# A change to a kernel

A Trainium2 kernel in raw Bass. Each change is traced through the code before it is run; then its result is given, and at the end why.

## The inputs

From the reference program:

~~~python
kernel_name = 'mk_decoder_preln_d2_seqx_r8_7fca3c'
~~~

The reference program's inputs, by name, type and shape:

~~~text
x: float32 [4, 256, 128]
ctx_1024: float32 [4, 256, 128]
mask_BxS2_ik0: int32 [4, 256]
L0_attn_wq: float32 [128, 128]
L0_attn_wk: float32 [128, 128]
L0_attn_wv: float32 [128, 128]
L0_xattn_Wq: float32 [128, 128]
L0_xattn_Wk: float32 [128, 128]
L0_xattn_Wv: float32 [128, 128]
L0_xattn_Wo: float32 [128, 128]
L0_xattn_W_bias: float32 [256, 256]
L0_ffn_w_gate: float32 [8, 128]
L0_ffn_w_in: float32 [8, 512, 128]
L0_ffn_w_out: float32 [8, 128, 512]
L1_attn_Wq: float32 [128, 128]
L1_attn_bq: float32 [128]
L1_attn_Wk: float32 [128, 128]
L1_attn_bk: float32 [128]
L1_attn_Wv: float32 [128, 128]
L1_attn_bv: float32 [128]
L1_attn_Wo: float32 [128, 128]
L1_attn_bo: float32 [128]
L1_xattn_WQ: float32 [128, 128]
L1_xattn_WK: float32 [128, 128]
L1_xattn_WV: float32 [128, 128]
L1_xattn_WO: float32 [128, 128]
L1_ffn_Wg: float32 [4, 128, 4]
L1_ffn_bg: float32 [4, 4]
L1_ffn_W1: float32 [4, 128, 512]
L1_ffn_b1: float32 [4, 512]
L1_ffn_W2: float32 [4, 512, 128]
L1_ffn_b2: float32 [4, 128]
~~~

## The kernel

This version passes the check below. Parts that the changes do not touch are left out, as marked.

~~~python
import concourse.bass as bass
from concourse import mybir
from contextlib import ExitStack
B, T, D = 4, 256, 128
H, DH = 16, 8
P = 128
NT = B * T // P
TPB = T // P
HALF = B * T // 2
HPG = 4
G = H // HPG
QUAD = P // HPG
MAXROW = 3 * DH
E0, F0 = 8, 512
E1, F1, R1 = 4, 512, 4
FC = F1 // P
LN_EPS, Z_EPS = 1e-5, 1e-6
class OwnOrder:
    def __init__(self, engine, semaphore):
        self.engine, self.semaphore, self.base, self.n = engine, semaphore, 0, 0
    def mark(self, instruction):
        instruction.then_inc(self.semaphore, 1)
        self.n += 1
    def wait(self):
        self.engine.wait_ge(self.semaphore, self.base + self.n)
    def step(self, instruction):
        self.mark(instruction)
        self.wait()
    def loop(self, i, per):
        self.outer, self.per = self.base + self.n, per
        self.base, self.n = i * per + self.outer, 0
    def end(self, count):
        assert self.n == self.per, self.n
        self.base, self.n = self.outer + count * self.per, 0
def decoder_kernel(nc, w, out, stop=99):
    f32, f32r, bf16 = mybir.dt.float32, mybir.dt.float32r, mybir.dt.bfloat16
    ALU, ACT, AX = mybir.AluOpType, mybir.ActivationFunctionType, mybir.AxisListType
    ds = bass.ds
    ctx = ExitStack()
    with ctx:
        def sb(name, shape, dt=f32):
            return ctx.enter_context(nc.sbuf_tensor(name, shape, dt))
        def sem(name):
            return ctx.enter_context(nc.semaphore(name))
        x = sb("x", [P, NT, D])
        ident = sb("ident", [P, P])
        identb = sb("identb", [P, P], bf16)
        trib = sb("trib", [P, 2, TPB, T], bf16)
        one_row = sb("one_row", [P, 1])
        sincos = sb("sincos", [P, TPB, 2])
        diag = sb("diag", [P, P])
        diag_h = sb("diag_h", [P, H])
        tie0 = sb("tie0", [P, E0, E0])
        tie1 = sb("tie1", [P, E1, E1])
        wgate0 = sb("wgate0", [P, E0])
        wi0 = sb("wi0", [P, E0, F0 // P, D])
        wo0 = sb("wo0", [P, E0, F0 // P, D])
        wqkv1 = sb("wqkv1", [P, 3, D])
        bqkv1 = sb("bqkv1", [P, 3, D])
        wo1 = sb("wo1", [P, D])
        bo1 = sb("bo1", [P, D])
        wx1 = sb("wx1", [P, 2, D])
        mask_i = sb("mask_i", [P, NT], mybir.dt.int32)
        wg1 = sb("wg1", [P, R1, E1])
        bg1 = sb("bg1", [P, R1, E1])
        b1 = sb("b1", [P, E1, FC])
        b2 = sb("b2", [P, E1])
        selr = sb("selr", [P, 2, G, 2, P], f32r)
        mean_w = sb("mean_w", [P, P])
        halfs = sb("halfs", [P, NT])
        v1_tok = sb("v1_tok", [P, NT, D])
        k1hi = sb("k1hi", [P, B * T], f32r)
        k1lo = sb("k1lo", [P, B * T], f32r)
        maskf = sb("maskf", [P, NT])
        early = ExitStack()
        def sb_early(name, shape, dt=f32):
            return early.enter_context(nc.sbuf_tensor(name, shape, dt))
        rope = sb_early("rope", [P, 2, T])
        w0 = sb_early("w0", [P, 5, D])
        ctxT = sb_early("ctxT", [P, B * T])
        wctx = sb_early("wctx", [P, 4, D])
        wx0 = sb_early("wx0", [P, 2, D])
        wbiasT = sb_early("wbiasT", [P, TPB, T])
        expbT = sb_early("expbT", [P, TPB, T])
        ek = sb_early("ek", [P, TPB, B, D])
        ekv = sb_early("ekv", [P, TPB, B, D])
        v_tok = sb_early("v_tok", [P, NT, D])
# ... lines 88 to 98 left out
        xn = sb("xn", [P, NT, D])
        xnT = sb("xnT", [P, B * T])
        big = sb("big", [P, 8192])
        bigr = sb("bigr", [P, 8192], f32r)
        ps = ctx.enter_context(nc.psum_tensor("ps", [P, 8, 512], f32))
        w1f = wo0[:, 0:E1, :, :].rearrange("p e c d -> p e (c d)")
        w2f = wi0[:, 0:E1, :, :]
        sel = big[:, 4096:6144].rearrange("p (a g i m) -> p a g i m", a=2, g=G, i=2)
        qt1 = big[:, 0:2048].rearrange("p (a n) -> p a n", a=2)
        qt2 = big[:, 2048:4096].rearrange("p (a n) -> p a n", a=2)
        qhi = bigr[:, 0:2048].rearrange("p (a n) -> p a n", a=2)
        qlo = bigr[:, 2048:4096].rearrange("p (a n) -> p a n", a=2)
        qs = sb("qs", [P, G, T], f32r)
# ... lines 112 to 119 left out
        eq = big[:, 0:1024]
# ... lines 121 to 141 left out
        vmean = sb("vmean", [P, B, D])
# ... lines 143 to 153 left out
        sel_e = sb("sel_e", [2 * E1, E1, P])
        oNT = sb("oNT", [P, TPB, P])
        rs = sb("rs", [P, TPB, H])
        S = {}
        def s(name):
            if name not in S:
                S[name] = sem(name)
            return S[name]
        LAYERS = ("at0", "xa0", "ff0", "at1", "xa1", "ff1")
        block = ctx.enter_context(nc.Block())
        def wait(engine, semaphore, value):
            if not isinstance(value, int) or value > 0:
                engine.wait_ge(semaphore, value)
        def there(b):
            return not isinstance(b, int) or b >= 0
        def pipelined(engine, step):
            def batch(b, first, follow):
                for k in range(H):
                    if not first:
                        step(H + k, b - 1, follow)
                    step(k, b, follow)
            for k in range(H // 2 - 1, H):
                step(k, -1, True)
            batch(0, True, True)
            with engine.Fori(1, B - 1) as b:
                batch(b, False, True)
            batch(B - 1, False, False)
            for k in range(H, 2 * H):
                step(k, B - 1, None)
        @block.sync
        def _(sp):
            def load(name, dst, src):
                sp.dma_start(dst, src).then_inc(s("ld_" + name), 16)
            load("x", x[:, :, :], w["x"].rearrange("(n p) d -> p n d", p=P))
            load("ident", ident[:, :], w["ident"])
            load("ctx", ctxT[:, :], w["ctxT"])
            load("ctx", wctx[:, :, :], w["wctx"])
            load("w0", w0[:, :, :], w["w0"])
            load("rope", rope[:, :, :], w["rope"])
            load("sel", sel, w["sel"])
            load("sel", one_row[:, :], w["one_row"])
            load("xa0", wx0[:, :, :], w["wx0"])
            load("xa0", wbiasT[:, :, :], w["wbiasT"])
            load("ff0", wi0[:, :, :, :], w["wi0"])
            load("ff0", wo0[:, :, :, :], w["wo0"])
            load("gate0", wgate0[:, :], w["wgate0"])
            load("gate0", tie0[:, :, :], w["tie0"].partition_broadcast(P))
            load("at1", wqkv1[:, :, :], w["wqkv1"])
            load("at1", bqkv1[:, :, :], w["bqkv1"].partition_broadcast(P))
            load("at1", wo1[:, :], w["wo1"])
            load("at1", bo1[:, :], w["bo1"].partition_broadcast(P))
            load("at1", sincos[:, :, :], w["sincos"])
            load("at1", diag[:, :], w["diag"])
            load("at1", diag_h[:, :], w["diag_h"])
            load("xa1", wx1[:, :, :], w["wx1"])
            load("xa1", trib[:, :, :, :], w["tri"])
            load("xa1", identb[:, :], w["identb"])
            load("xa1", mask_i[:, :], w["mask"])
            load("ff1", wg1[:, :, :], w["wg1"])
            load("ff1", bg1[:, :, :], w["bg1"].partition_broadcast(P))
            load("ff1", b1[:, :, :], w["b1"])
            load("ff1", b2[:, :], w["b2"])
            load("ff1", tie1[:, :, :], w["tie1"].partition_broadcast(P))
            load("ff1", sel_e[:, :, :], w["sel_e"])
            def attention_keys(L):
                def keys(b, g):
                    if g % 2 == 0:
                        sp.wait_ge(s(L + "_ksev"), 1 + 2 * b + g // 2 + 1)
                        sp.sem_inc(s("keys_stacked"), 1)
                    sp.wait_ge(s(L + "_s"), H * b + HPG * g + HPG)
                    for j in range(HPG):
                        rows = slice(QUAD * j, QUAD * j + QUAD)
                        sp.dma_start(km[rows, HPG * g + j, :].bitcast(f32), ks[rows, g, :].bitcast(f32)
                                     ).then_inc(s(L + "_km%d" % g), 16)
                for g in range(G):
                    keys(0, g)
                with sp.Fori(1, B) as b:
                    for g in range(G):
                        keys(b, g)
            attention_keys("at0")
            sp.wait_ge(s("we_pe"), E0)
            load("w1", w1f, w["w1"])
            load("w1", w2f, w["w2"])
# ... lines 237 to 241 left out
            if stop < 5:
                for n, c in (("ff0", 2), ("gate0", 2), ("at1", 7), ("xa1", 4), ("ff1", 6), ("w1", 2), ("xa0", 2), ("ctx", 2)):
                    sp.wait_ge(s("ld_" + n), 16 * c)
        @block.gpsimd
        def _(pool):
# ... lines 247 to 253 left out
            pool.wait_ge(s("const"), 5)
            pool.memset(vaug[:, :, :, DH:DH + 1], 1.0).then_inc(s("const"), 1)
            pool.wait_ge(s("const"), 6)
            def layernorm(L):
                pool.wait_ge(s("ln_mv"), NT * (LAYERS.index(L) + 1))
                own.step(pool.tensor_scalar(vare[:, :], mv[:, :, 1], LN_EPS, None, ALU.add))
                pool.tensor_tensor(rstd[:, :], vare[:, :], halfs[:, :], ALU.pow).then_inc(s("ln_rstd"), 1)
            def attention_values(L, vals):
                with pool.Fori(0, B) as b:
                    for g in range(G):
                        pool.wait_ge(s(L + "_pv"), G * b + g + 1)
                        pool.tensor_copy(vaug[:, :, HPG * g:HPG * g + HPG, 0:DH],
                                         vals[:, ds(TPB * b, TPB), HPG * DH * g:HPG * DH * (g + 1)]
                                         .rearrange("p k (h d) -> p k h d", d=DH)).then_inc(s(L + "_vaug"), 1)
            layernorm("at0")
            for u in range(4):
                qk, hf = u % 2, u // 2
                c = slice(hf * HALF, hf * HALF + HALF)
                pool.wait_ge(s("at0_rot"), 2 * (u + 1))
                pool.tensor_tensor(qt1[:, qk, c], qt1[:, qk, c], qt2[:, qk, c], ALU.add).then_inc(s("at0_sum"), 1)
                pool.wait_ge(s("at0_hi"), u + 1)
                pool.tensor_tensor(qlo[:, qk, c], qt1[:, qk, c], qhi[:, qk, c].bitcast(f32), ALU.subtract
                                   ).then_inc(s("at0_lo"), 1)
            pool.wait_ge(s("at0_vev"), 2)
            attention_values("at0", v_tok)
            pool.wait_ge(s("ctx_ek"), 1)
            pool.tensor_tensor(ekv[:, :, :, :], ek[:, :, :, :], ekv[:, :, :, :], ALU.mult).then_inc(s("ctx_ekv"), 1)
            if stop == 0:
                return
# ... lines 283 to 288 left out
            own.mark(pool.tensor_copy(w2hi[:, :, :, :], w2f))
            own.wait()
            own.mark(pool.tensor_tensor(w1lo[:, :, :], w1f, w1hi[:, :, :].bitcast(f32), ALU.subtract))
            pool.tensor_tensor(w2lo[:, :, :, :], w2f, w2hi[:, :, :, :].bitcast(f32), ALU.subtract).then_inc(s("w1split"), 1)
# ... lines 293 to 322 left out
            def round_(r):
                for u in range(2 * E1):
# ... lines 325 to 327 left out
                    pool.wait_ge(s("ff1_pad"), 2 + U)
                    pool.tensor_tensor(cur[:, c], cur[:, c], yw[:, u % 2, :], ALU.add).then_inc(s("ff1_pad"), 1)
            with pool.Fori(0, R1) as r:
                round_(r)
        @block.scalar
        def _(act):
# ... lines 334 to 338 left out
            act.sem_inc(s("ff1_gel"), 4)
            act.sem_inc(s("ff1_ctev"), 1)
            act.sem_inc(s("ff1_cwb"), 1)
            def evacuate_xnT(L):
                for hf in range(2):
                    act.wait_ge(s("ln_xT"), 2 * LAYERS.index(L) + hf + 1)
                    act.activation(xnT[:, hf * HALF:hf * HALF + HALF], ps[:, 6 + hf, :], ACT.Copy
                                   ).then_inc(s(L + "_xnT"), 1)
            for n in range(NT):
                b, jt = n // TPB, n % TPB
                act.wait_ge(s("ctx_pe"), n + 1)
                act.activation(ek[:, jt, b, :], ps[:, n, 0:D], ACT.Copy)
                act.activation(ekv[:, jt, b, :], ps[:, n, D:2 * D], ACT.Copy)
                act.activation(v1_tok[:, n, :], ps[:, n, 2 * D:3 * D], ACT.Copy).then_inc(s("ctx_ev"), 1)
            for hf in range(2):
                act.wait_ge(s("ctx_pe"), NT + hf + 1)
                act.activation(k1hi[:, hf * HALF:hf * HALF + HALF], ps[:, hf, :], ACT.Copy).then_inc(s("ctx_ev"), 1)
            evacuate_xnT("at0")
            for hf in range(2):
                act.wait_ge(s("at0_v"), hf + 1)
                act.activation(v_tok[:, 4 * hf:4 * hf + 4, :], ps[:, 4 + hf, :].rearrange("p (n d) -> p n d", d=D),
                               ACT.Copy).then_inc(s("at0_vev"), 1)
            for u in range(4):
                qk, hf = u % 2, u // 2
                c = slice(hf * HALF, hf * HALF + HALF)
                act.wait_ge(s("at0_sum"), u + 1)
                act.activation(qhi[:, qk, c], qt1[:, qk, c], ACT.Copy).then_inc(s("at0_hi"), 1)
            act.wait_ge(s("ctx_kd"), 1)
            act.activation(ek[:, :, :, :], ek[:, :, :, :], ACT.Exp).then_inc(s("ctx_ek"), 1)
            act.wait_ge(s("ctx_bd"), 1)
            act.activation(expbT[:, :, :], expbT[:, :, :], ACT.Exp).then_inc(s("ctx_ek"), 1)
            def attention(L, causal):
                def stacked_keys(b, gg):
                    act.wait_ge(s(L + "_kstk"), 2 * b + gg + 1)
                    for g in (2 * gg, 2 * gg + 1):
                        wait(act, s(L + "_km%d" % g), 16 * HPG * b)
                    act.activation(ks[:, 2 * gg:2 * gg + 2, :], ps[:, 7, :].rearrange("p (g t) -> p g t", g=2),
                                   ACT.Identity, bias=one_row[:, :]).then_inc(s(L + "_ksev"), 1)
                def stacked_queries(b, gg):
                    act.wait_ge(s(L + "_qstk"), 2 * b + gg + 1)
                    act.activation(qs[:, 2 * gg:2 * gg + 2, :], ps[:, 6, :].rearrange("p (g t) -> p g t", g=2),
                                   ACT.Copy).then_inc(s(L + "_qsev"), 1)
                def step(k, b, follow):
                    if 7 <= k < H + 7:
                        h = k - 7
                        if there(b):
                            act.wait_ge(s(L + "_s"), H + H * b + h + 1)
                            if h % HPG == 0:
                                act.wait_ge(s(L + "_pv"), G + G * b + h // HPG - 1)
                            act.activation(prob[:, h % 8, :, :], ps[:, 2 + h % 2, :].rearrange("p (k t) -> p k t", k=TPB),
                                           ACT.Exp, scale=DH ** -0.5).then_inc(s(L + "_exp"), 1)
                    if k == 7 and there(b):
                        stacked_queries(b, 1)
                    if k == 15 and follow:
                        stacked_queries(b + 1, 0)
                    if k in (8, 15) and follow:
                        stacked_keys(b + 1, int(k == 15))
                    if k in (17, 25) and there(b):
                        gg = k // 8 - 2
                        act.wait_ge(s(L + "_pv"), G + G * b + 2 * gg + 2)
                        act.activation(oT[:, 2 * gg:2 * gg + 2, :], ps[:, 4, :].rearrange("p (g t) -> p g t", g=2),
                                       ACT.Copy).then_inc(s(L + "_oT"), 1)
                    if causal and k == 29 and there(b):
                        act.wait_ge(s(L + "_onT"), b + 1)
                        act.activation(oNT[:, :, :], ps[:, 7, 0:TPB * P].rearrange("p (t n) -> p t n", t=TPB),
                                       ACT.Copy).then_inc(s(L + "_onTev"), 1)
                pipelined(act, step)
            attention("at0", False)
            for k in range(2):
                act.wait_ge(s("we_pe"), 4 * (k + 1))
                act.activation(we0[:, 4 * k:4 * k + 4, :], ps[:, 4 + k, :].rearrange("p (e d) -> p e d", d=D),
                               ACT.Copy).then_inc(s("we_ev"), 1)
            if stop == 0:
                return
            evacuate_xnT("xa0")
            for hf in range(2):
                act.wait_ge(s("xa0_q"), hf + 1)
                act.activation(eq[:, hf * HALF:hf * HALF + HALF], ps[:, 0, :], ACT.Exp, scale=-1.0
                               ).then_inc(s("xa0_eq"), 1)
            if stop == 1:
                return
            evacuate_xnT("ff0")
            act.wait_ge(s("ff0_dif"), 1)
# ... lines 422 to 425 left out
            for b in range(B):
                act.wait_ge(s("at1_sub"), b + 1)
                act.activation(qkv[:, b % 2, :, 0:2 * D], qkv[:, b % 2, :, 0:2 * D], ACT.Exp).then_inc(s("at1_ex"), 1)
                if b >= 1:
                    act.wait_ge(s("at1_aT"), b)
# ... lines 431 to 445 left out
            def spread_weights(U, u):
                act.wait_ge(s("ff1_bcd"), U + 1)
                act.activation(cwb[:, u % 8, :], ps[:, 6, :], ACT.Copy).then_inc(s("ff1_cwb"), 1)
# ... lines 449 to 455 left out
            def gate_tanh(Hf):
                act.wait_ge(s("ff1_dif"), Hf + 1)
                act.activation(dif[:, 0:4 * E1], dif[:, 0:4 * E1], ACT.Tanh).then_inc(s("ff1_th"), 1)
            def gate_rows(Hf, hf):
                act.wait_ge(s("ff1_ct"), Hf + 1)
                act.activation(cwT[:, hf, :], ps[0:2 * E1, 7, :], ACT.Copy).then_inc(s("ff1_ctev"), 1)
# ... lines 462 to 483 left out
        def _(dve):
# ... lines 485 to 490 left out
                dve.sem_inc(s(L + "_res"), TPB)
            dve.sem_inc(s("ff1_glo"), 4)
            dve.sem_inc(s("ff1_cmb"), 2)
            def layernorm(L):
                own.wait()
                for n in range(NT):
                    own.mark(v.bn_stats(stats[:, n, :], x[:, n, :]))
                own.wait()
                for n in range(NT):
                    v.bn_aggr(mv[:, n, :], stats[:, n, :]).then_inc(s("ln_mv"), 1)
                dve.wait_ge(s("ln_rstd"), LAYERS.index(L) + 1)
                for n in range(NT):
                    v.tensor_scalar(xn[:, n, :], x[:, n, :], mv[:, n, 0:1], rstd[:, n:n + 1], ALU.subtract, ALU.mult
                                    ).then_inc(s(L + "_xn"), 1)
            dve.wait_ge(s("ld_x"), 16)
            dve.wait_ge(s("ld_sel"), 32)
            own.mark(v.tensor_copy(selr[:, :, :, :, :], sel))
            layernorm("at0")
            dve.wait_ge(s("ctx_ev"), NT)
            m01, m23, mk = (big[:, n * 256:n * 256 + 256].rearrange("p (k d) -> p k d", k=TPB) for n in (16, 17, 18))
            own.mark(v.tensor_tensor(m01, ek[:, :, 0, :], ek[:, :, 1, :], ALU.max))
            own.mark(v.tensor_tensor(m23, ek[:, :, 2, :], ek[:, :, 3, :], ALU.max))
            own.wait()
            own.step(v.tensor_tensor(mk, m01, m23, ALU.max))
            for k in range(TPB):
                last = v.tensor_tensor(ek[:, k, :, :], ek[:, k, :, :], mk[:, k:k + 1, :].broadcast_to([P, B, D]),
                                       ALU.subtract)
            last.then_inc(s("ctx_kd"), 1)
            dve.wait_ge(s("ctx_ev"), NT + 2)
            for hf in range(2):
                c = slice(hf * HALF, hf * HALF + HALF)
                v.tensor_tensor(k1lo[:, c], ps[:, hf, :], k1hi[:, c].bitcast(f32), ALU.subtract).then_inc(s("ctx_lo"), 1)
            dve.wait_ge(s("ctx_vm"), 1)
            v.tensor_copy(vmean[:, :, :], ps[:, 2, :].rearrange("p (b d) -> p b d", b=B)).then_inc(s("ctx_lo"), 1)
            dve.wait_ge(s("ld_rope"), 16)
            for u in range(4):
                qk, hf = u % 2, u // 2
                c = slice(hf * HALF, hf * HALF + HALF)
                for part_, dst in ((0, qt1), (1, qt2)):
                    dve.wait_ge(s("at0_qk"), 2 * u + part_ + 1)
                    v.tensor_tensor(dst[:, qk, c].rearrange("p (b t) -> p b t", b=2),
                                    ps[:, 2 * qk + part_, :].rearrange("p (b t) -> p b t", b=2),
                                    rope[:, part_:part_ + 1, :].broadcast_to([P, 2, T]), ALU.mult
                                    ).then_inc(s("at0_rot"), 1)
            dve.wait_ge(s("ld_xa0"), 32)
            v.tensor_tensor(expbT[:, :, :], wbiasT[:, :, :], wbiasT[:, :, :], ALU.subtract).then_inc(s("ctx_bd"), 1)
            def attention(L, causal):
                def step(k, b, follow):
                    if not there(b):
# ... lines 540 to 579 left out
                dve.wait_ge(s(L + "_res"), TPB * B + TPB)
            dve.wait_ge(s("const"), 6)
            attention("at0", False)
            def finish():
                own.wait()
                dve.sem_inc(s("final"), 2)
            if stop == 0:
                return finish()
            layernorm("xa0")
            for hf in range(2):
                c = slice(hf * HALF, hf * HALF + HALF)
                dve.wait_ge(s("xa0_eq"), hf + 1)
# ... lines 592 to 596 left out
                xb = x[:, 4 * hf:4 * hf + 4, :]
                v.tensor_tensor(xb, xb, ps[:, 3, :].rearrange("p (n d) -> p n d", d=D), ALU.add).then_inc(s("xa0_res"), 1)
            dve.wait_ge(s("xa0_res"), 2)
            if stop == 1:
# ... lines 601 to 715 left out
            def split_cur(hf):
                c = slice(hf * HALF, hf * HALF + HALF)
                own.step(v.tensor_copy(xhi[:, c], cur[:, c]))
                v.tensor_tensor(xlo[:, c], cur[:, c], xhi[:, c].bitcast(f32), ALU.subtract).then_inc(s("ff1_xs"), 1)
            def gate_a(Hf, r):
                dve.wait_ge(s("ff1_lg"), Hf + 1)
                gates_before(ps[:, 7, 0:4 * E1].rearrange("p (n e) -> p n e", e=E1),
                             bg1[:, ds(r, 1), :].broadcast_to([P, 4, E1]), tie1[:, :, :], 4, E1
                             ).then_inc(s("ff1_dif"), 1)
# ... lines 725 to 779 left out
            for hf in range(2):
                dve.wait_ge(s("fin_T"), hf + 1)
                xb = x[:, 4 * hf:4 * hf + 4, :]
                v.tensor_tensor(xb, xb, ps[:, hf, :].rearrange("p (n d) -> p n d", d=D), ALU.add).then_inc(s("final"), 1)
        @block.tensor
        def _(pe):
# ... lines 786 to 789 left out
            def transpose_xn(L):
                for n in range(NT):
                    pe.wait_ge(s(L + "_xn"), n + 1)
                    last = pe.transpose(ps[:, 6 + n // 4, (n % 4) * P:(n % 4) * P + P], xn[:, n, :], ident[:, :])
                    if n % 4 == 3:
                        last.then_inc(s("ln_xT"), 1)
            pe.wait_ge(s("ld_ctx"), 32)
            for n in range(NT):
                pe.matmul(ps[:, n, 0:3 * D], ctxT[:, n * P:n * P + P], wctx[:, 0:3, :], start=True, stop=True
                          ).then_inc(s("ctx_pe"), 1)
            for hf in range(2):
                pe.wait_ge(s("ctx_ev"), hf + 1)
                pe.matmul(ps[:, hf, :], wctx[:, 3, :], ctxT[:, hf * HALF:hf * HALF + HALF], start=True, stop=True
                          ).then_inc(s("ctx_pe"), 1)
            pe.wait_ge(s("const"), 5)
            pe.wait_ge(s("ctx_ev"), NT)
            for b in range(B):
                for k in range(TPB):
                    last = pe.matmul(ps[:, 2, b * D:b * D + D], mean_w[:, :], v1_tok[:, TPB * b + k, :],
                                     start=(k == 0), stop=(k == TPB - 1))
            last.then_inc(s("ctx_vm"), 1)
            pe.wait_ge(s("ld_ident"), 16)
            transpose_xn("at0")
            pe.wait_ge(s("ld_w0"), 16)
            pe.wait_ge(s("ctx_lo"), 3)
            for hf in range(2):
                pe.wait_ge(s("at0_xnT"), hf + 1)
                c = slice(hf * HALF, hf * HALF + HALF)
                for k in range(4):
                    if hf:
                        pe.wait_ge(s("at0_rot"), k + 1)
                    pe.matmul(ps[:, k, :], w0[:, k, :], xnT[:, c], start=True, stop=True).then_inc(s("at0_qk"), 1)
                for n in range(4):
                    tile = 4 * hf + n
                    last = pe.matmul(ps[:, 4 + hf, n * D:n * D + D], xnT[:, tile * P:tile * P + P], w0[:, 4, :],
                                     start=True, stop=True)
                last.then_inc(s("at0_v"), 1)
            def attention(L, causal, k_hi, k_lo):
                def stack(side, b, g, bank, hi, lo, done):
                    o = ps[:, bank, (g % 2) * T:(g % 2) * T + T]
                    pe.matmul(o, selr[:, side, g, 0, :], hi[:, ds(b * T, T)], start=True, stop=False)
                    last = pe.matmul(o, selr[:, side, g, 1, :], lo[:, ds(b * T, T)], start=False, stop=True)
                    if g % 2:
                        last.then_inc(done, 1)
                def stack_queries(b, g):
                    if g % 2 == 0:
                        pe.wait_ge(s(L + "_qsev"), 2 * b + g // 2 + 1)
                    stack(0, b, g, 6, qhi[:, 0, :], qlo[:, 0, :], s(L + "_qstk"))
                def stack_keys(b, g):
                    if g % 2 == 0:
                        pe.wait_ge(s(L + "_ksev"), 2 * b + g // 2 + 1)
                        wait(pe, s(L + "_on"), 1 + TPB * (b - 2 + g // 2))
                        if causal:
                            wait(pe, s(L + "_res"), TPB + TPB * (b - 2 + g // 2))
# ... lines 844 to 917 left out
                            last = pe.matmul(ps[:, 7, t * D:t * D + D], oNT[:, t, :], wx1[:, 1, :],
                                             start=True, stop=True)
                        last.then_inc(s(L + "_wo"), 1)
                pipelined(pe, step)
            pe.wait_ge(s("at0_lo"), 4)
            pe.wait_ge(s("at0_vev"), 2)
            attention("at0", False, qhi[:, 1, :], qlo[:, 1, :])
            pe.wait_ge(s("ld_ff0"), 32)
            for e in range(E0):
                for c in range(F0 // P):
                    last = pe.matmul(ps[:, 4 + e // 4, (e % 4) * D:(e % 4) * D + D], wi0[:, e, c, :], wo0[:, e, c, :],
                                     start=(c == 0), stop=(c == F0 // P - 1))
                last.then_inc(s("we_pe"), 1)
            if stop == 0:
                return
            transpose_xn("xa0")
            pe.wait_ge(s("ld_xa0"), 32)
            pe.wait_ge(s("ctx_ek"), 2)
            pe.wait_ge(s("ctx_ekv"), 1)
            for hf in range(2):
                pe.wait_ge(s("xa0_xnT"), hf + 1)
                if hf:
                    pe.wait_ge(s("xa0_eq"), 1)
                    pe.wait_ge(s("xa0_y"), 1)
                pe.matmul(ps[:, 0, :], wx0[:, 0, :], xnT[:, hf * HALF:hf * HALF + HALF], start=True, stop=True
# ... lines 943 to 946 left out
                            last = pe.matmul(ps[:, bank, bl * T:bl * T + T], src[:, k, 2 * hf + bl, :], expbT[:, k, :],
                                             start=(k == 0), stop=(k == TPB - 1))
                last.then_inc(s("xa0_dn"), 1)
                pe.wait_ge(s("xa0_y"), hf + 1)
                if hf:
                    pe.wait_ge(s("xa0_res"), 1)
                for n in range(4):
# ... lines 954 to 960 left out
            pe.wait_ge(s("ld_gate0"), 32)
            pe.wait_ge(s("we_ev"), 2)
            pe.wait_ge(s("ff0_xnT"), 2)
            for n in range(NT):
# ... lines 965 to 1053 left out
            def gate_rows(Hf):
                pe.wait_ge(s("ff1_cwd"), Hf + 1)
                for n in range(4):
                    last = pe.transpose(ps[0:2 * E1, 7, n * P:n * P + P], cwhl[:, n, :], ident[:, :])
                last.then_inc(s("ff1_ct"), 1)
# ... lines 1059 to 1151 left out
def laid_out(a):
    import numpy as np
    T_ = lambda m: np.ascontiguousarray(np.asarray(m).T)
# ... lines 1155 to 1182 left out
def kernel(**inputs):
# ... lines 1184 to 1188 left out
    w = {n[3:]: nc.dram_tensor(n, m.shape, mybir.dt.from_np(m.dtype), kind="ExternalInput").ap() for n, m in arrays.items()}
    out = nc.dram_tensor("out", (B * T, D), mybir.dt.float32, kind="ExternalOutput").ap()
# ... lines 1191 to 1194 left out
~~~

## The check

Each version is built for the chip and then run in the instruction-level simulator with its race detector on. The run must end, and the outputs must be finite and agree with the reference within bounds. A version can fail by a data race, a semaphore race, a deadlock, NaN or inf, wrong values, a read of memory that it has not written, or a refusal by the build. The simulator fills memory that was never written with NaN and refuses most reads of bytes that still belong to an earlier tile. The race detector takes semaphore waits and drains, with what follows from them, as order. Queue order serves between TensorE's matmuls and transposes, except in the row-tile case below; on another engine it does not order a compute instruction's write after an earlier compute instruction's read, whatever the distance. It also counts as data races, when nothing orders them, two engines on one PSUM bank and 32-partition quadrant, reads included; two matmuls from different row tiles of one tiling mode into one bank and quadrant; and two Pool instructions in which different Q7 cores both read or both write the same 16 partitions, the cores being counted from each operand's start partition. A wait on an engine's compute instruction covers its earlier compute instructions. Most reads of SBUF or PSUM bytes last written under another tensor's name are refused, padding included.

## Change 1, to the kernel above

~~~diff
--- before.py
+++ after.py
@@ -104,8 +104,10 @@
         w1f = wo0[:, 0:E1, :, :].rearrange("p e c d -> p e (c d)")
         w2f = wi0[:, 0:E1, :, :]
         sel = big[:, 4096:6144].rearrange("p (a g i m) -> p a g i m", a=2, g=G, i=2)
-        qt1 = big[:, 0:2048].rearrange("p (a n) -> p a n", a=2)
-        qt2 = big[:, 2048:4096].rearrange("p (a n) -> p a n", a=2)
+        rot1 = (big[:, 0:1024].rearrange("p (a n) -> p a n", a=2),
+                xn[:, :, :].rearrange("p (a t) d -> p a (t d)", a=2))
+        rot2 = tuple(big[:, n:n + 1024].rearrange("p (a n) -> p a n", a=2) for n in (1024, 7168))
+        ctx_max = big[:, 6144:6912].rearrange("p (m k d) -> p m k d", m=3, k=TPB)
         qhi = bigr[:, 0:2048].rearrange("p (a n) -> p a n", a=2)
         qlo = bigr[:, 2048:4096].rearrange("p (a n) -> p a n", a=2)
         qs = sb("qs", [P, G, T], f32r)
@@ -166,7 +168,7 @@
                 engine.wait_ge(semaphore, value)
         def there(b):
             return not isinstance(b, int) or b >= 0
-        def pipelined(engine, step):
+        def pipelined(engine, step, before_first=None, before_loop=None):
             def batch(b, first, follow):
                 for k in range(H):
                     if not first:
@@ -174,7 +176,11 @@
                     step(k, b, follow)
             for k in range(H // 2 - 1, H):
                 step(k, -1, True)
+            if before_first:
+                before_first()
             batch(0, True, True)
+            if before_loop:
+                before_loop()
             with engine.Fori(1, B - 1) as b:
                 batch(b, False, True)
             batch(B - 1, False, False)
@@ -185,9 +191,6 @@
             def load(name, dst, src):
                 sp.dma_start(dst, src).then_inc(s("ld_" + name), 16)
             load("x", x[:, :, :], w["x"].rearrange("(n p) d -> p n d", p=P))
-            load("ident", ident[:, :], w["ident"])
-            load("ctx", ctxT[:, :], w["ctxT"])
-            load("ctx", wctx[:, :, :], w["wctx"])
             load("w0", w0[:, :, :], w["w0"])
             load("rope", rope[:, :, :], w["rope"])
             load("sel", sel, w["sel"])
@@ -266,14 +269,23 @@
                                          vals[:, ds(TPB * b, TPB), HPG * DH * g:HPG * DH * (g + 1)]
                                          .rearrange("p k (h d) -> p k h d", d=DH)).then_inc(s(L + "_vaug"), 1)
             layernorm("at0")
-            for u in range(4):
-                qk, hf = u % 2, u // 2
-                c = slice(hf * HALF, hf * HALF + HALF)
-                pool.wait_ge(s("at0_rot"), 2 * (u + 1))
-                pool.tensor_tensor(qt1[:, qk, c], qt1[:, qk, c], qt2[:, qk, c], ALU.add).then_inc(s("at0_sum"), 1)
-                pool.wait_ge(s("at0_hi"), u + 1)
-                pool.tensor_tensor(qlo[:, qk, c], qt1[:, qk, c], qhi[:, qk, c].bitcast(f32), ALU.subtract
-                                   ).then_inc(s("at0_lo"), 1)
+            pool.wait_ge(s("ctx_ev"), NT)
+            own.mark(pool.tensor_tensor(ctx_max[:, 0, :, :], ek[:, :, 0, :], ek[:, :, 1, :], ALU.max))
+            own.mark(pool.tensor_tensor(ctx_max[:, 1, :, :], ek[:, :, 2, :], ek[:, :, 3, :], ALU.max))
+            own.wait()
+            own.step(pool.tensor_tensor(ctx_max[:, 2, :, :], ctx_max[:, 0, :, :], ctx_max[:, 1, :, :], ALU.max))
+            for k in range(TPB):
+                pool.tensor_tensor(ek[:, k, :, :], ek[:, k, :, :],
+                                   ctx_max[:, 2, k:k + 1, :].broadcast_to([P, B, D]), ALU.subtract).then_inc(s("ctx_kd"), 1)
+            pool.wait_ge(s("ld_xa0"), 32)
+            pool.tensor_tensor(expbT[:, :, :], wbiasT[:, :, :], wbiasT[:, :, :], ALU.subtract).then_inc(s("ctx_kd"), 1)
+            for n, a in enumerate((1, 0)):
+                pool.wait_ge(s("at0_rot"), 4 + 2 * (n + 1))
+                pool.tensor_tensor(rot1[1][:, a, :], rot1[1][:, a, :], rot2[1][:, a, :], ALU.add).then_inc(s("at0_sum1"), 1)
+            for n, a in enumerate((1, 0)):
+                pool.wait_ge(s("at0_hi"), 2 + n + 1)
+                pool.tensor_tensor(qlo[:, a, HALF:2 * HALF], rot1[1][:, a, :], qhi[:, a, HALF:2 * HALF].bitcast(f32),
+                                   ALU.subtract).then_inc(s("at0_lo1"), 1)
             pool.wait_ge(s("at0_vev"), 2)
             attention_values("at0", v_tok)
             pool.wait_ge(s("ctx_ek"), 1)
@@ -339,34 +351,40 @@
             act.sem_inc(s("ff1_gel"), 4)
             act.sem_inc(s("ff1_ctev"), 1)
             act.sem_inc(s("ff1_cwb"), 1)
+            for name, dst, src in (("ctx", ctxT[:, :], "ctxT"), ("ctx", wctx[:, :, :], "wctx"),
+                                   ("ident", ident[:, :], "ident")):
+                act.dma_start(dst, w[src]).then_inc(s("ld_" + name), 16)
             def evacuate_xnT(L):
                 for hf in range(2):
                     act.wait_ge(s("ln_xT"), 2 * LAYERS.index(L) + hf + 1)
                     act.activation(xnT[:, hf * HALF:hf * HALF + HALF], ps[:, 6 + hf, :], ACT.Copy
                                    ).then_inc(s(L + "_xnT"), 1)
-            for n in range(NT):
-                b, jt = n // TPB, n % TPB
-                act.wait_ge(s("ctx_pe"), n + 1)
-                act.activation(ek[:, jt, b, :], ps[:, n, 0:D], ACT.Copy)
-                act.activation(ekv[:, jt, b, :], ps[:, n, D:2 * D], ACT.Copy)
-                act.activation(v1_tok[:, n, :], ps[:, n, 2 * D:3 * D], ACT.Copy).then_inc(s("ctx_ev"), 1)
-            for hf in range(2):
-                act.wait_ge(s("ctx_pe"), NT + hf + 1)
-                act.activation(k1hi[:, hf * HALF:hf * HALF + HALF], ps[:, hf, :], ACT.Copy).then_inc(s("ctx_ev"), 1)
+            def context(tiles):
+                for n in tiles:
+                    b, jt = n // TPB, n % TPB
+                    act.wait_ge(s("ctx_pe"), n + 1)
+                    act.activation(ek[:, jt, b, :], ps[:, 4 + n % 2, 0:D], ACT.Copy)
+                    act.activation(ekv[:, jt, b, :], ps[:, 4 + n % 2, D:2 * D], ACT.Copy)
+                    act.activation(v1_tok[:, n, :], ps[:, 4 + n % 2, 2 * D:3 * D], ACT.Copy).then_inc(s("ctx_ev"), 1)
+            def rotated(hf):
+                for n, a in enumerate((1, 0)):
+                    act.wait_ge(s(("at0_sum", "at0_sum1")[hf]), n + 1)
+                    act.activation(qhi[:, a, hf * HALF:hf * HALF + HALF], rot1[hf][:, a, :], ACT.Copy
+                                   ).then_inc(s("at0_hi"), 1)
+            context(range(NT // 2))
             evacuate_xnT("at0")
             for hf in range(2):
                 act.wait_ge(s("at0_v"), hf + 1)
-                act.activation(v_tok[:, 4 * hf:4 * hf + 4, :], ps[:, 4 + hf, :].rearrange("p (n d) -> p n d", d=D),
+                act.activation(v_tok[:, 4 * hf:4 * hf + 4, :], ps[:, 6 + hf, :].rearrange("p (n d) -> p n d", d=D),
                                ACT.Copy).then_inc(s("at0_vev"), 1)
-            for u in range(4):
-                qk, hf = u % 2, u // 2
-                c = slice(hf * HALF, hf * HALF + HALF)
-                act.wait_ge(s("at0_sum"), u + 1)
-                act.activation(qhi[:, qk, c], qt1[:, qk, c], ACT.Copy).then_inc(s("at0_hi"), 1)
-            act.wait_ge(s("ctx_kd"), 1)
-            act.activation(ek[:, :, :, :], ek[:, :, :, :], ACT.Exp).then_inc(s("ctx_ek"), 1)
-            act.wait_ge(s("ctx_bd"), 1)
-            act.activation(expbT[:, :, :], expbT[:, :, :], ACT.Exp).then_inc(s("ctx_ek"), 1)
+            rotated(0)
+            context(range(NT // 2, NT))
+            def before_at0_scores():
+                act.wait_ge(s("ctx_kd"), TPB)
+                act.activation(ek[:, :, :, :], ek[:, :, :, :], ACT.Exp).then_inc(s("ctx_ek"), 1)
+                act.wait_ge(s("ctx_kd"), TPB + 1)
+                act.activation(expbT[:, :, :], expbT[:, :, :], ACT.Exp).then_inc(s("ctx_ek"), 1)
+                rotated(1)
             def attention(L, causal):
                 def stacked_keys(b, gg):
                     act.wait_ge(s(L + "_kstk"), 2 * b + gg + 1)
@@ -402,19 +420,25 @@
                         act.wait_ge(s(L + "_onT"), b + 1)
                         act.activation(oNT[:, :, :], ps[:, 7, 0:TPB * P].rearrange("p (t n) -> p t n", t=TPB),
                                        ACT.Copy).then_inc(s(L + "_onTev"), 1)
-                pipelined(act, step)
+                pipelined(act, step, None if causal else before_at0_scores)
             attention("at0", False)
+            if stop == 0:
+                return
+            for hf in range(2):
+                act.wait_ge(s("ctx_k1"), hf + 1)
+                act.activation(k1hi[:, hf * HALF:hf * HALF + HALF], ps[:, hf, :], ACT.Copy).then_inc(s("ctx_hi"), 1)
+            act.wait_ge(s("ctx_vm"), 1)
+            act.activation(vmean[:, :, :], ps[:, 2, :].rearrange("p (b d) -> p b d", b=B), ACT.Copy
+                           ).then_inc(s("ctx_vme"), 1)
+            evacuate_xnT("xa0")
+            for hf in range(2):
+                act.wait_ge(s("xa0_q"), hf + 1)
+                act.activation(eq[:, hf * HALF:hf * HALF + HALF], ps[:, 0, :], ACT.Exp, scale=-1.0
+                               ).then_inc(s("xa0_eq"), 1)
             for k in range(2):
                 act.wait_ge(s("we_pe"), 4 * (k + 1))
                 act.activation(we0[:, 4 * k:4 * k + 4, :], ps[:, 4 + k, :].rearrange("p (e d) -> p e d", d=D),
                                ACT.Copy).then_inc(s("we_ev"), 1)
-            if stop == 0:
-                return
-            evacuate_xnT("xa0")
-            for hf in range(2):
-                act.wait_ge(s("xa0_q"), hf + 1)
-                act.activation(eq[:, hf * HALF:hf * HALF + HALF], ps[:, 0, :], ACT.Exp, scale=-1.0
-                               ).then_inc(s("xa0_eq"), 1)
             if stop == 1:
                 return
             evacuate_xnT("ff0")
@@ -491,49 +515,46 @@
                 dve.sem_inc(s(L + "_res"), TPB)
             dve.sem_inc(s("ff1_glo"), 4)
             dve.sem_inc(s("ff1_cmb"), 2)
-            def layernorm(L):
+            def layernorm(L, meanwhile=None):
                 own.wait()
                 for n in range(NT):
                     own.mark(v.bn_stats(stats[:, n, :], x[:, n, :]))
                 own.wait()
                 for n in range(NT):
                     v.bn_aggr(mv[:, n, :], stats[:, n, :]).then_inc(s("ln_mv"), 1)
+                if meanwhile:
+                    meanwhile()
                 dve.wait_ge(s("ln_rstd"), LAYERS.index(L) + 1)
                 for n in range(NT):
                     v.tensor_scalar(xn[:, n, :], x[:, n, :], mv[:, n, 0:1], rstd[:, n:n + 1], ALU.subtract, ALU.mult
                                     ).then_inc(s(L + "_xn"), 1)
             dve.wait_ge(s("ld_x"), 16)
+            layernorm("at0")
             dve.wait_ge(s("ld_sel"), 32)
             own.mark(v.tensor_copy(selr[:, :, :, :, :], sel))
-            layernorm("at0")
-            dve.wait_ge(s("ctx_ev"), NT)
-            m01, m23, mk = (big[:, n * 256:n * 256 + 256].rearrange("p (k d) -> p k d", k=TPB) for n in (16, 17, 18))
-            own.mark(v.tensor_tensor(m01, ek[:, :, 0, :], ek[:, :, 1, :], ALU.max))
-            own.mark(v.tensor_tensor(m23, ek[:, :, 2, :], ek[:, :, 3, :], ALU.max))
-            own.wait()
-            own.step(v.tensor_tensor(mk, m01, m23, ALU.max))
-            for k in range(TPB):
-                last = v.tensor_tensor(ek[:, k, :, :], ek[:, k, :, :], mk[:, k:k + 1, :].broadcast_to([P, B, D]),
-                                       ALU.subtract)
-            last.then_inc(s("ctx_kd"), 1)
-            dve.wait_ge(s("ctx_ev"), NT + 2)
-            for hf in range(2):
-                c = slice(hf * HALF, hf * HALF + HALF)
-                v.tensor_tensor(k1lo[:, c], ps[:, hf, :], k1hi[:, c].bitcast(f32), ALU.subtract).then_inc(s("ctx_lo"), 1)
-            dve.wait_ge(s("ctx_vm"), 1)
-            v.tensor_copy(vmean[:, :, :], ps[:, 2, :].rearrange("p (b d) -> p b d", b=B)).then_inc(s("ctx_lo"), 1)
             dve.wait_ge(s("ld_rope"), 16)
-            for u in range(4):
-                qk, hf = u % 2, u // 2
-                c = slice(hf * HALF, hf * HALF + HALF)
-                for part_, dst in ((0, qt1), (1, qt2)):
-                    dve.wait_ge(s("at0_qk"), 2 * u + part_ + 1)
-                    v.tensor_tensor(dst[:, qk, c].rearrange("p (b t) -> p b t", b=2),
-                                    ps[:, 2 * qk + part_, :].rearrange("p (b t) -> p b t", b=2),
+            def rotate(hf, n, a):
+                for part_, dst in enumerate((rot1[hf], rot2[hf])):
+                    dve.wait_ge(s("at0_qk"), 4 * hf + 2 * n + part_ + 1)
+                    v.tensor_tensor(dst[:, a, :].rearrange("p (b t) -> p b t", b=2),
+                                    ps[:, 2 * a + part_, :].rearrange("p (b t) -> p b t", b=2),
                                     rope[:, part_:part_ + 1, :].broadcast_to([P, 2, T]), ALU.mult
                                     ).then_inc(s("at0_rot"), 1)
-            dve.wait_ge(s("ld_xa0"), 32)
-            v.tensor_tensor(expbT[:, :, :], wbiasT[:, :, :], wbiasT[:, :, :], ALU.subtract).then_inc(s("ctx_bd"), 1)
+            def rotated_sum(n, a):
+                dve.wait_ge(s("at0_rot"), 2 * (n + 1))
+                v.tensor_tensor(rot1[0][:, a, :], rot1[0][:, a, :], rot2[0][:, a, :], ALU.add).then_inc(s("at0_sum"), 1)
+            def rotated_rest(n, a):
+                dve.wait_ge(s("at0_hi"), n + 1)
+                v.tensor_tensor(qlo[:, a, 0:HALF], rot1[0][:, a, :], qhi[:, a, 0:HALF].bitcast(f32), ALU.subtract
+                                ).then_inc(s("at0_lo"), 1)
+            rotate(0, 0, 1)
+            rotated_sum(0, 1)
+            rotate(0, 1, 0)
+            rotated_rest(0, 1)
+            rotated_sum(1, 0)
+            rotate(1, 0, 1)
+            rotated_rest(1, 0)
+            rotate(1, 1, 0)
             def attention(L, causal):
                 def step(k, b, follow):
                     if not there(b):
@@ -585,7 +606,13 @@
                 dve.sem_inc(s("final"), 2)
             if stop == 0:
                 return finish()
-            layernorm("xa0")
+            def k1_rest():
+                for hf in range(2):
+                    c = slice(hf * HALF, hf * HALF + HALF)
+                    dve.wait_ge(s("ctx_hi"), hf + 1)
+                    v.tensor_tensor(k1lo[:, c], ps[:, hf, :], k1hi[:, c].bitcast(f32), ALU.subtract
+                                    ).then_inc(s("ctx_lo"), 1)
+            layernorm("xa0", k1_rest)
             for hf in range(2):
                 c = slice(hf * HALF, hf * HALF + HALF)
                 dve.wait_ge(s("xa0_eq"), hf + 1)
@@ -793,38 +820,35 @@
                     last = pe.transpose(ps[:, 6 + n // 4, (n % 4) * P:(n % 4) * P + P], xn[:, n, :], ident[:, :])
                     if n % 4 == 3:
                         last.then_inc(s("ln_xT"), 1)
+            def context(tiles):
+                for n in tiles:
+                    if n >= 2:
+                        pe.wait_ge(s("ctx_ev"), n - 1)
+                    pe.matmul(ps[:, 4 + n % 2, 0:3 * D], ctxT[:, n * P:n * P + P], wctx[:, 0:3, :], start=True, stop=True
+                              ).then_inc(s("ctx_pe"), 1)
+            def rotary_projections(hf):
+                c = slice(hf * HALF, hf * HALF + HALF)
+                for n, k in enumerate((2, 3, 0, 1)):
+                    if hf:
+                        pe.wait_ge(s("at0_rot"), n + 1)
+                    pe.matmul(ps[:, k, :], w0[:, k, :], xnT[:, c], start=True, stop=True).then_inc(s("at0_qk"), 1)
             pe.wait_ge(s("ld_ctx"), 32)
-            for n in range(NT):
-                pe.matmul(ps[:, n, 0:3 * D], ctxT[:, n * P:n * P + P], wctx[:, 0:3, :], start=True, stop=True
-                          ).then_inc(s("ctx_pe"), 1)
-            for hf in range(2):
-                pe.wait_ge(s("ctx_ev"), hf + 1)
-                pe.matmul(ps[:, hf, :], wctx[:, 3, :], ctxT[:, hf * HALF:hf * HALF + HALF], start=True, stop=True
-                          ).then_inc(s("ctx_pe"), 1)
-            pe.wait_ge(s("const"), 5)
-            pe.wait_ge(s("ctx_ev"), NT)
-            for b in range(B):
-                for k in range(TPB):
-                    last = pe.matmul(ps[:, 2, b * D:b * D + D], mean_w[:, :], v1_tok[:, TPB * b + k, :],
-                                     start=(k == 0), stop=(k == TPB - 1))
-            last.then_inc(s("ctx_vm"), 1)
+            context(range(NT // 2))
             pe.wait_ge(s("ld_ident"), 16)
             transpose_xn("at0")
             pe.wait_ge(s("ld_w0"), 16)
-            pe.wait_ge(s("ctx_lo"), 3)
+            pe.wait_ge(s("at0_xnT"), 1)
+            rotary_projections(0)
             for hf in range(2):
                 pe.wait_ge(s("at0_xnT"), hf + 1)
-                c = slice(hf * HALF, hf * HALF + HALF)
-                for k in range(4):
-                    if hf:
-                        pe.wait_ge(s("at0_rot"), k + 1)
-                    pe.matmul(ps[:, k, :], w0[:, k, :], xnT[:, c], start=True, stop=True).then_inc(s("at0_qk"), 1)
                 for n in range(4):
                     tile = 4 * hf + n
-                    last = pe.matmul(ps[:, 4 + hf, n * D:n * D + D], xnT[:, tile * P:tile * P + P], w0[:, 4, :],
+                    last = pe.matmul(ps[:, 6 + hf, n * D:n * D + D], xnT[:, tile * P:tile * P + P], w0[:, 4, :],
                                      start=True, stop=True)
                 last.then_inc(s("at0_v"), 1)
-            def attention(L, causal, k_hi, k_lo):
+            context(range(NT // 2, NT))
+            rotary_projections(1)
+            def attention(L, causal, k_hi, k_lo, before_first=None, before_loop=None):
                 def stack(side, b, g, bank, hi, lo, done):
                     o = ps[:, bank, (g % 2) * T:(g % 2) * T + T]
                     pe.matmul(o, selr[:, side, g, 0, :], hi[:, ds(b * T, T)], start=True, stop=False)
@@ -918,24 +942,38 @@
                             last = pe.matmul(ps[:, 7, t * D:t * D + D], oNT[:, t, :], wx1[:, 1, :],
                                              start=True, stop=True)
                         last.then_inc(s(L + "_wo"), 1)
-                pipelined(pe, step)
-            pe.wait_ge(s("at0_lo"), 4)
+                pipelined(pe, step, before_first, before_loop)
             pe.wait_ge(s("at0_vev"), 2)
-            attention("at0", False, qhi[:, 1, :], qlo[:, 1, :])
-            pe.wait_ge(s("ld_ff0"), 32)
-            for e in range(E0):
-                for c in range(F0 // P):
-                    last = pe.matmul(ps[:, 4 + e // 4, (e % 4) * D:(e % 4) * D + D], wi0[:, e, c, :], wo0[:, e, c, :],
-                                     start=(c == 0), stop=(c == F0 // P - 1))
-                last.then_inc(s("we_pe"), 1)
+            pe.wait_ge(s("at0_lo"), 2)
+            attention("at0", False, qhi[:, 1, :], qlo[:, 1, :],
+                      lambda: (pe.wait_ge(s("at0_rot"), 8), pe.wait_ge(s("ctx_ev"), NT)),
+                      lambda: pe.wait_ge(s("at0_lo1"), 2))
             if stop == 0:
                 return
+            for hf in range(2):
+                pe.matmul(ps[:, hf, :], wctx[:, 3, :], ctxT[:, hf * HALF:hf * HALF + HALF], start=True, stop=True
+                          ).then_inc(s("ctx_k1"), 1)
+            pe.wait_ge(s("const"), 6)
+            for b in range(B):
+                for k in range(TPB):
+                    last = pe.matmul(ps[:, 2, b * D:b * D + D], mean_w[:, :], v1_tok[:, TPB * b + k, :],
+                                     start=(k == 0), stop=(k == TPB - 1))
+            last.then_inc(s("ctx_vm"), 1)
+            def expert_products(experts):
+                pe.wait_ge(s("ld_ff0"), 32)
+                for e in experts:
+                    for c in range(F0 // P):
+                        last = pe.matmul(ps[:, 4 + e // 4, (e % 4) * D:(e % 4) * D + D], wi0[:, e, c, :], wo0[:, e, c, :],
+                                         start=(c == 0), stop=(c == F0 // P - 1))
+                    last.then_inc(s("we_pe"), 1)
             transpose_xn("xa0")
             pe.wait_ge(s("ld_xa0"), 32)
             pe.wait_ge(s("ctx_ek"), 2)
             pe.wait_ge(s("ctx_ekv"), 1)
             for hf in range(2):
                 pe.wait_ge(s("xa0_xnT"), hf + 1)
+                pe.wait_ge(s("ctx_lo"), 2)
+                pe.wait_ge(s("ctx_vme"), 1)
                 if hf:
                     pe.wait_ge(s("xa0_eq"), 1)
                     pe.wait_ge(s("xa0_y"), 1)
@@ -947,6 +985,7 @@
                             last = pe.matmul(ps[:, bank, bl * T:bl * T + T], src[:, k, 2 * hf + bl, :], expbT[:, k, :],
                                              start=(k == 0), stop=(k == TPB - 1))
                 last.then_inc(s("xa0_dn"), 1)
+                expert_products(range(4 * hf, 4 * hf + 4))
                 pe.wait_ge(s("xa0_y"), hf + 1)
                 if hf:
                     pe.wait_ge(s("xa0_res"), 1)
~~~

### Trace

1. Hunks in order.
 - Views: `qt1`/`qt2` are replaced by `rot1` (big 0:1024, and `xn`) and `rot2` (big 1024:2048 and 7168:8192). `ctx_max` is big 6144:6912.
 - `pipelined` gains two hooks.
 - SP loses the ident and ctx loads.
 - Pool gains the context maxima, subtractions and `expbT`, and handles only half 1 of the rotation.
 - ACT gains three DMAs, a split `context` on banks 4 and 5, `rotated`, `before_at0_scores`, later `k1hi`/`vmean`, and a later `we0` evacuation.
 - DVE gets a reordered `selr`, `rotate`/`rotated_sum`/`rotated_rest`, and `k1_rest` inside `layernorm("xa0")`.
 - PE gets context on banks 4/5, projections in order 2,3,0,1, v on banks 6/7, k1 and vmean after at0, and expert products inside xa0.

2. Context on two banks. PE writes `ps[:, 4 + n % 2, ...]` with `ctx_ev >= n - 1` for n >= 2. At n=2 it needs 1 (tile 0, bank 4, copied), at n=4 it needs 3 (tile 2), and at n=7 it needs 6 (tile 5). The increment sits on the last of ACT's three copies, so it covers all of them. Each bank is free before its rewrite.

3. Can the split context deadlock? ACT runs tiles 0–3, the xnT evacuations, the v evacuations, `rotated(0)`, then tiles 4–7. PE runs tiles 0–3, transposes, `rotary_projections(0)`, v, then tiles 4–7. PE tile 6 needs `ctx_ev >= 5`, so ACT must finish `rotated(0)`. That needs `at0_sum` 2, hence `at0_rot` 4, hence `at0_qk` 4, which PE issued before v. The chain ends.

4. Banks 6/7. Transposes fill them, ACT copies them, and v goes to `6 + hf` after `at0_xnT >= hf + 1`. `rotary_projections(0)` reads only the first half of xnT, after `at0_xnT >= 1`; half 1 is read after the v loop has waited for 2. The attention prologue stacks into 6 and 7 after `at0_vev >= 2`.

5. Rotation counts. Matmul n goes to bank (2,3,0,1)[n] and raises `at0_qk`. DVE waits `4 * hf + 2 * n + part_ + 1` and reads bank `2 * a + part_`, with (n,a) = (0,1),(1,0). For hf=0 the waits are 1,2 on banks 2,3 and 3,4 on banks 0,1. For hf=1 PE waits `at0_rot` 1..4, each the read of the same bank. Pool waits 6 and 8, which match the half-1 pairs.

6. Half 0 on DVE. `rotated_sum` waits its own `at0_rot` 2 and 4, both below what has been issued by then. ACT waits `at0_sum` 1, 2 and raises `at0_hi` 1, 2. `rotated_rest` waits 1, 2 and so also has the completed sum. DVE's `rotated_rest(0, 1)` stands after `rotate(0, 1, 0)`, and ACT needs nothing later to reach `at0_hi` 1.

7. Half 1 in `xn`. Is xn still being transposed when `rotate(1, 0, 1)` writes it? The write waits `at0_qk >= 5`, a PE matmul later than every transpose, and a wait on an engine's compute instruction covers its earlier compute instructions. The view `(a t) d -> a (t d)` gives [P, 2, 512], matching. Pool adds, ACT waits `at0_sum1`, and Pool waits `at0_hi` 3 and 4. `layernorm("xa0")` rewrites xn only after at0 attention, which rests on `at0_lo1 >= 2`; that follows both the Pool and ACT reads.

8. Is qlo half 1 waited for early enough? Batch 0 stacks for b+1 = 1, columns 256:512, below HALF = 512. The first column of half 1 belongs to b=2, stacked in loop trip b=1, after `before_loop`. The prologue stacks b=0. `at0_lo >= 2` covers columns 0:512 of both operands.

9. Does that wait close a cycle? ACT's `before_first` runs after its prologue and needs `ctx_kd` 3, from Pool after `ctx_ev >= 8`, already given in step 3. It then needs `at0_sum1` 2, from Pool after `at0_rot` 8. Pool then needs `at0_hi` 4. None of it needs batch 0. PE's `before_first` waits `at0_rot` 8 and `ctx_ev` 8, from work before attention. SP reaches `wbiasT` with no prior wait.

10. Pool maxima. Two marked maxima, `own.wait()`, then a step on the third. This orders the in-place `ek` writes after the reads and makes slot 2 visible. `ctx_kd` is 1, 2 for the subtractions and 3 for expbT, all from Pool; ACT waits 2 and 3. Operands start at partition 0, so the same cores hold the same partitions, and none is PSUM.

11. Big space: sel ends at 6144, `ctx_max` ends at 6912, `rot2[1]` starts at 7168. `eq` overlaps `rot1[0]`, whose last reads precede `at0_lo`, hence attention and xa0. Lines 112 to 119 and 121 to 141 are left out, so another early view in 6144:8192 cannot be excluded.

12. Moved and removed waits. DVE's first `own.wait()` may now have value 0; a wait for 0 is immediate, as the Bass memcpy's first wait shows. `selr` precedes `at0_lo` on DVE, so PE is covered; `ld_sel` 32 covers `one_row` through PE to ACT. PE's `const >= 5` is gone before attention. Is the km padding ordered? Pool waits `const >= 6` before `layernorm("at0")`; ln_rstd, xn and the transpose wait carry that to PE. The ident and ctx DMAs from ACT meet waits 16 and 32.

13. k1 after attention. PE writes banks 0, 1, 2 with no new wait apart from `const`. Bank 2 was read by ACT's Exp, and value products presumably wait on exp. Who last read banks 0 and 1? The lines are left out (`step`, 844 to 917). The printed readers are ACT on 2/3 (scores), 4 (`oT`), 6 and 7, while the keys' `_on` wait guards bank 7. Nothing printed puts a late at0 read in banks 0/1, and had DVE read them, the dependent PE work would usually wait first.

14. Reads of k1. ACT copies bank hf at `ctx_k1 >= hf + 1`. DVE reads it after `ctx_hi >= hf + 1`, so the two engines never share it. ACT then reads bank 2 after `ctx_vm`. PE's xa0 query into bank 0 waits `ctx_lo >= 2` and `ctx_vme >= 1`. `k1_rest` waits need only PE and ACT work issued before the xa0 transposes, so the norm does not block itself.

15. Expert products in xa0: experts 0–3 on bank 4, 4–7 on bank 5. ACT copies after `we_pe` 4 and 8, now behind both eq copies. PE's second half needs only `xa0_eq` 1, `xa0_y` 1 and similar, not `we_ev`. ff0 waits `we_ev >= 2`. The denominator banks lie in lines 943 to 946, left out; bank 3 is the projection. SP's `w1` load waits `we_pe >= 8`, still after the last read of wi0/wo0. Pool's wait for it lies in 283 to 288, left out; it would deadlock only if placed before `layernorm("xa0")`.

16. Early tensors. `ctxT` and `wctx` are now read after at0, and later tensors may reuse that space. The w1 split follows `ld_w1`, hence `we_pe` 8, hence the k1 matmuls. Other xa0 inputs (`expbT`, `ek`, `wx0`) are early too and read later still, so reuse of the space already had to come after this point.

17. Forecast. Every printed count and order closes. The riskiest new access is DVE and Pool using `xn` for half 1, closed by `at0_qk >= 5` and `at0_lo1 >= 2`. What remains is hidden: banks 0/1 at the end of at0, xa0's banks, and views of big. A data race would be the likeliest failure, but a pass is forecast.

Verdict before the run: it passes the check (chance of passing: 80 in 100).

### Result

The version was refused by the build.

~~~text
AssertionError: tensor_tensor on nc.gpsimd: max with in0 dt.float32, in1 dt.float32 and out dt.float32 has no Pool-engine datapath: with a floating-point out the Pool engine runs only pow, or add, subtract and mult on floating-point inputs (neuron-cc: NCC_IBIR766 "the Pool engine only supports pow/add/subtract/mult for float TensorTensor", or NCC_IXCG966 / NCC_IXCG083 when in0 is a 32- or 64-bit integer); use nc.vector.tensor_tensor
  line 1230, in kernel: decoder_kernel(nc, w, out)
  line 248, in decoder_kernel: @block.gpsimd
  line 273, in _: own.mark(pool.tensor_tensor(ctx_max[:, 0, :, :], ek[:, :, 0, :], ek[:, :, 1, :], ALU.max))
~~~

## Trying a fix

The message says that the build refuses `tensor_tensor` with `max` on `nc.gpsimd` when in0, in1 and out are float32: for a floating-point out the Pool engine runs only pow, add, subtract and mult. Change 1 moved the context maxima from DVE to Pool. The line named is the first of three, writing `ctx_max[:, 0, :, :]`; the maxima into slots 1 and 2 would be refused in turn. Step 10 checked their order and partitions, not the operation. The other Pool arithmetic printed is add, subtract, mult or pow. A repair can compute the maxima on DVE and signal Pool before its in-place subtractions. After `rotate(1, 1, 0)` they delay no rotation product, and `ctx_ev` 8 no longer depends on later DVE work. The subtractions and `expbT` can stay on Pool.

~~~diff
--- before.py
+++ after.py
@@ -270,9 +270,5 @@
                                          .rearrange("p k (h d) -> p k h d", d=DH)).then_inc(s(L + "_vaug"), 1)
             layernorm("at0")
-            pool.wait_ge(s("ctx_ev"), NT)
-            own.mark(pool.tensor_tensor(ctx_max[:, 0, :, :], ek[:, :, 0, :], ek[:, :, 1, :], ALU.max))
-            own.mark(pool.tensor_tensor(ctx_max[:, 1, :, :], ek[:, :, 2, :], ek[:, :, 3, :], ALU.max))
-            own.wait()
-            own.step(pool.tensor_tensor(ctx_max[:, 2, :, :], ctx_max[:, 0, :, :], ctx_max[:, 1, :, :], ALU.max))
+            pool.wait_ge(s("ctx_max"), 1)
             for k in range(TPB):
                 pool.tensor_tensor(ek[:, k, :, :], ek[:, k, :, :],
@@ -556,4 +552,9 @@
             rotated_rest(1, 0)
             rotate(1, 1, 0)
+            dve.wait_ge(s("ctx_ev"), NT)
+            own.mark(v.tensor_tensor(ctx_max[:, 0, :, :], ek[:, :, 0, :], ek[:, :, 1, :], ALU.max))
+            own.mark(v.tensor_tensor(ctx_max[:, 1, :, :], ek[:, :, 2, :], ek[:, :, 3, :], ALU.max))
+            own.wait()
+            v.tensor_tensor(ctx_max[:, 2, :, :], ctx_max[:, 0, :, :], ctx_max[:, 1, :, :], ALU.max).then_inc(s("ctx_max"), 1)
             def attention(L, causal):
                 def step(k, b, follow):
~~~

DVE ran these maxima before the change, so the refusal should go. `ctx_max` 1 covers the third maximum and the earlier reads of `ek`, so Pool's subtractions are ordered. DVE waits only for ACT and PE work that its earlier rotation steps already released, so no cycle appears. One semaphore is added. The main risk is a second fault that the refusal hid, such as a clash in the left-out views of `big` or in PSUM banks 0 and 1 after at0. Chance of passing: 71 in 100.

The patched version passed the check.

The pass confirms that the three float32 maxima on Pool were what the build refused, and that no second fault showed in the simulator; the patched version was not run on a chip. The patch cures the fault. It gives up the maxima on Pool, and Pool's first half-1 sum, which itself needs `at0_rot` 6, now stands behind all eight rotation products and the maxima. The place after `rotate(1, 1, 0)` is not proven to be the only one that works.

## Why change 1 failed

The deciding rule comes from the message: which ALU operations a Pool `tensor_tensor` may use depends on the operand dtypes. Here they are set by the default `dt=f32` of `sb` and `sb_early`, which `ek` and `big` take. Before the change these maxima ran as `v.tensor_tensor(m01, ..., ALU.max)`, on an engine that accepts the operation, and that choice of engine protected them.

On a chip. The build refuses this version, so no program exists and nothing reaches a chip.

The trace in hindsight. Step 10 went wrong. It took up the Pool maxima but tested only order, cores and memory, and closed legality with "Operands start at partition 0, so the same cores hold the same partitions, and none is PSUM." That Pool accepts max on float32 was assumed.

The printed code gave a warning. Before the change every printed float max was issued on `v`, and Pool's printed `tensor_tensor` calls used only `pow`, `add`, `subtract` and `mult`. The diff therefore brought a new pair of engine and ALU operation. That contrast does not prove a refusal, but it marks the operand check as open. Step 17 then stated "Every printed count and order closes" without a list of such pairs, named a data race as the likeliest failure, and forecast a pass, which was wrong.

Step 13 closed banks 0 and 1 on "would usually wait first", which is no order. The patched version keeps the k1 and vmean lines as change 1 wrote them and passed, so the check found no fault there; the argument given in the step still does not show why.

Step 6 has a slip that decides nothing: when `rotated_sum` waits for `at0_rot` 2 and 4, exactly 2 and 4 rotation products have been issued, so the waited values equal what has been issued and are not below it. The waits can still be met.

To carry over. When a change moves an elementwise instruction to Pool, check its ALU operation and dtypes as well as its waits, partitions and memory. For `tensor_tensor` with a floating-point output on Pool, as the message puts it, the engine runs only pow, or add, subtract and mult on floating-point inputs.
